# A change to a kernel

A Trainium2 kernel in raw Bass. Each change is traced through the code before it is run; then its result is given, and at the end why.

## The inputs

From the reference program:

~~~python
kernel_name = 'mk_adaln_ffn_d2_seqx_r4_870a35'
~~~

The reference program's inputs, by name, type and shape:

~~~text
x: float32 [4, 512, 512]
fside_BxSxS_0: float32 [4, 512, 512]
cond_512: float32 [4, 128]
L0_cond_w: float32 [512]
L0_cond_u: float32 [512]
L0_ffn_gate_w: float32 [16, 512]
L0_ffn_w1: float32 [16, 352, 512]
L0_ffn_w2: float32 [16, 512, 352]
L0_ffn_w3: float32 [16, 352, 512]
L0_ffn_sw1: float32 [704, 512]
L0_ffn_sw2: float32 [512, 704]
L0_ffn_sw3: float32 [704, 512]
L1_cond_w: float32 [512]
L1_cond_u: float32 [512]
L1_ffn_w1: float32 [2048, 512]
L1_ffn_b1: float32 [2048]
L1_ffn_ln_g: float32 [2048]
L1_ffn_ln_b: float32 [2048]
L1_ffn_w2: float32 [512, 2048]
L1_ffn_b2: float32 [512]
~~~

## The kernel

This version passes the check below. Parts that the changes do not touch are left out, as marked.

~~~python
from contextlib import ExitStack
import concourse.bass as bass
from concourse import mybir
P = 128
F32 = mybir.dt.float32
F32R = mybir.dt.float32r
BF16 = mybir.dt.bfloat16
I32 = mybir.dt.int32
ALU = mybir.AluOpType
ACT = mybir.ActivationFunctionType
AX_X = mybir.AxisListType.X
B, T, C = 4, 512, 512
CK = C // P
TT = T // P
NT = B * TT
E, TOPK = 16, 2
F = 352
FT = 3
SF = 704
SFT = 6
INNER = 2048
IK = INNER // P
NBLK = (B * T * TOPK + E * (P - 1)) // P
# ... lines 24 to 28 left out
def ds(i, n=1):
    return bass.ds(i, n)
def f32(ap):
    return ap.bitcast(F32)
def build(nc, xT, kT, x, cond, wu, gate, sw13, sw2, w13, w2, w1p, w2p, b1, lng, lnb, b2, out,
          xslots, yslots, yshared, upto=5):
    with ExitStack() as ctx:
# ... lines 36 to 38 left out
        def region(nbytes):
            at = top[0]
            top[0] += nbytes + (-nbytes % 32)
            return at
        def at(name, shape, dt, offset):
            return nc.alloc_sbuf_tensor_at(name, shape, dt, offset=offset)
# ... lines 45 to 49 left out
        def place(offset, tensors):
            got = []
            for name, shape, dt in tensors:
                got.append(at(name, shape, dt, offset))
                offset += size(shape, dt) + (-size(shape, dt) % 64)
            return got, offset
# ... lines 56 to 60 left out
        decay = keep("decay", [P, 2, B, CK], F32)
        wu_sb = keep("wu_sb", [P, 4, CK], F32)
        probs = keep("probs", [P, NT, E], F32)
# ... lines 64 to 68 left out
        turn = keep("turn", [1, NBLK + 1], I32)
        unit_out = keep("unit_out", [P, B, CK], F32)
        unit_u = keep("unit_u", [P, B, CK], F32)
        wscale = keep("wscale", [P, 2], F32)
        A = region(2 * 4 * (2 * CK * SF + SFT * C))
        Bx = region(2 * 2 * CK * T * 4)
        Ch = region(2 * SFT * T * 4)
        D = region(NT * C * 4)
        W = region(40960)
        Y = region(2 * C * 4)
        assert top[0] <= nc.sbuf_usable_end, (top[0], nc.sbuf_usable_end)
# ... lines 80 to 95 stand in the diff
        class Sems:
            def __init__(self, ctx_, tag):
                self.ctx, self.tag, self.made = ctx_, tag, {}
            def __getitem__(self, name):
                if name not in self.made:
                    self.made[name] = self.ctx.enter_context(nc.semaphore(f"{self.tag}_{name}"))
                return self.made[name]
        with ExitStack() as st:
            s = Sems(st, "c")
            (cond_sb, ea, tf, dfac, ofac), _ = place(A, [
                ("cond_sb", [P, B], F32), ("ea", [P, 2, CK], F32), ("tf", [P, B], F32), ("dfac", [P, B], F32),
# ... lines 107 to 110 left out
            def _(sp):
                sp.dma_start(cond_sb[:], cond).then_inc(s["small_in"], 16)
                sp.dma_start(wu_sb[:], wu).then_inc(s["small_in"], 16)
# ... lines 114 to 123 left out
            def _(pe):
                pe.wait_ge(s["small_in"], 32)
                pe.wait_ge(s["tables"], 1)
                pe.matmul(ps_c[:, 0:B], ones[:], cond_sb[:], start=True, stop=True).then_inc(s["cond_sum"], 1)
            @block.scalar
            def _(act):
                act.wait_ge(s["small_in"], 32)
                wv = wu_sb[:].rearrange("p (l k) c -> p l k c", k=2)[:, :, 0, :]
                act.activation(ea[:], wv, ACT.Exp).then_inc(s["exp_w"], 1)
                act.wait_ge(s["exp_w"], 1)
                act.activation(ea[:], ea[:], ACT.Exp, scale=-1.0).then_inc(s["exp_w"], 1)
                act.wait_ge(s["cond_sum"], 1)
                act.activation(tf[:], ps_c[:, 0:B], ACT.Exp, scale=-1.0).then_inc(s["exp_s"], 1)
            @block.vector
            def _(dve):
# ... lines 139 to 141 left out
                dve.reciprocal(tf[:], tf[:]).then_inc(s["tf"], 1)
                dve.wait_ge(s["tf"], 2)
                dve.tensor_scalar(dfac[:], tf[:], 0.5, 0.5, ALU.mult, ALU.add).then_inc(s["tf"], 1)
                dve.tensor_scalar(ofac[:], tf[:], 0.2, 0.8, ALU.mult, ALU.add).then_inc(s["tf"], 1)
                dve.wait_ge(s["tf"], 3)
                dve.wait_ge(s["exp_w"], 2)
                for b in range(B):
                    dve.tensor_scalar(decay[:, :, b, :], ea[:], dfac[:, b:b + 1], None, ALU.mult).then_inc(s["decay"], 1)
# ... lines 150 to 200 stand in the diff
                for j in range(2):
                    dve.tensor_tensor_scan(bw[:, j, ::-1], d.to_broadcast([P, T]), ev[:, p, j, ::-1], 0.0,
                                           ALU.mult, ALU.add).then_inc(s["step"], 1)
                dve.wait_ge(s["step"], steps * u + 4)
                dve.scalar_tensor_tensor(out=fw[:, :, 0:T - 1], in0=bw[:, :, 1:T], scalar=d, in1=fw[:, :, 0:T - 1],
                                         op0=ALU.mult, op1=ALU.add).then_inc(s["step"], 1)
                dve.wait_ge(s["uv_ready"], u + 1)
# ... lines 208 to 227 stand in the diff
            return
# ... lines 229 to 236 stand in the diff
                ("s2h", [P, SFT, C], F32R), ("s2l", [P, SFT, C], F32R)])
            (xh, xl), _ = place(Bx, [("xh", [P, 2, CK, T], F32R), ("xl", [P, 2, CK, T], F32R)])
            (hh, hl), _ = place(Ch, [("hh", [P, SFT, T], F32R), ("hl", [P, SFT, T], F32R)])
            stage = at("stage", [P, 4, SF], F32, D + 8 * C * 4)
# ... lines 241 to 248 stand in the diff
            ps_y = st.enter_context(nc.psum_tensor("ps_y", [P, 2, C], F32))
            ps_lg = ps_l[:, 0:TT * E].rearrange("p (t e) -> p t e", e=E)
            block = st.enter_context(nc.Block())
            pieces = [(sw13[w, c], s13h[:, w, c], s13l[:, w, c], P, SF) for w in range(2) for c in range(CK)]
            for f in range(SFT):
                rows = min(P, SF - f * P)
                pieces.append((sw2[f * P:f * P + rows], s2h[0:rows, f], s2l[0:rows, f], rows, C))
# ... lines 256 to 288 stand in the diff
            def _(pool):
# ... lines 290 to 451 stand in the diff
                        r = rows_of(f)
                        hi, lo = hh[0:r, f, t * P:(t + 1) * P], hl[0:r, f, t * P:(t + 1) * P]
                        for i, (l_, r_) in enumerate(((hi, s2h[0:r, f]), (hi, s2l[0:r, f]), (lo, s2h[0:r, f]))):
                            last = pe.matmul(ps_y[:, t % 2], l_, r_, start=(f == 0 and i == 0),
# ... lines 456 to 480 stand in the diff
            s = Sems(st, "r")
            NW = 2 * NPIECE
            (raw,), _ = place(A, [("raw", [P, NW, PIECE], F32)])
            tables, end = place(Ch, [
                ("below", [P, P], BF16), ("ones_b", [P, P], BF16), ("mask", [P, NT, E], BF16),
                ("index16", [P, E], F32), ("full", [P, NT], F32), ("block_no", [1, NBLK + 1], F32),
                ("top", [P, NT], F32), ("cand", [P, NT, E], F32), ("chosen", [P, TOPK, NT, E], F32),
                ("rank", [P, NT, E], F32), ("many", [P, E, NT], F32), ("blocks", [P, E], F32),
                ("ends", [P, E], F32), ("first", [P, E], F32), ("slotf", [P, TOPK, NT], F32),
                ("count", [P, E], F32), ("past", [1, NBLK + 1, E], F32), ("owner", [1, NBLK + 1], F32),
                ("change", [1, NBLK + 1], F32), ("changes", [1, NBLK + 1], F32),
# ... lines 492 to 496 left out
            ps_r = st.enter_context(nc.psum_tensor("ps_r", [P, NT, E], F32))
            ps_n = st.enter_context(nc.psum_tensor("ps_n", [P, 512], F32))
# ... lines 499 to 505 left out
            def _(pool):
# ... lines 507 to 517 left out
                for t in range(NT):
                    for k in range(TOPK):
                        pool.indirect_dma_start(
                            xslots, bass.IndirectOffsetOnAxis(ap=slot[:, k, t:t + 1], axis=0),
                            tok[:, t], None).then_inc(s["scattered"], 16)
                pool.wait_ge(s["scattered"], 16 * NT * TOPK)
            @block.scalar
            def _(act):
                act.wait_ge(s["centred"], 1)
                act.activation(probs[:], probs[:], ACT.Exp).then_inc(s["exped"], 1)
# ... lines 528 to 533 left out
                for m in range(NW):
                    act.wait_ge(s["rounded"], m + 1)
                    wq = (w1q if m < NPIECE else w2q)[:, m % NPIECE]
                    act.activation(wq, raw[:, m], ACT.Copy, bias=-ROUND).then_inc(s["ternary"], 1)
            @block.tensor
            def _(pe):
# ... lines 540 to 542 left out
                for t in range(NT - 1):
                    last = pe.matmul(ps_r[:, t + 1:NT], ones_b[:], mask[:, t].unsqueeze(1).to_broadcast([P, NT - 1 - t, E]),
                                     start=False, stop=t == NT - 2, skip_group_check=True)
                for t in range(NT):
                    last = pe.matmul(ps_n[:, 0:E], ones_b[:], mask[:, t], start=t == 0, stop=t == NT - 1)
# ... lines 548 to 617 left out
        with ExitStack() as st:
# ... lines 619 to 627 left out
            (rawu, rawd, rows_in, hid, gatev, ah, al, bh, bl, ev, uv, fw, bw), end = place(Ch, [
# ... lines 629 to 634 left out
                ("fw1", [P, 2, T], F32), ("bw1", [P, 2, T], F32)])
            assert end <= W, (end, W)
            (k_in,), end = place(W + 32768, [("k_in1", [P, 2, T], F32)])
            assert end <= Y
            ps_x = st.enter_context(nc.psum_tensor("ps_x", [P, CK, P], F32))
            ps_h = st.enter_context(nc.psum_tensor("ps_h", [P, 4, P], F32))
            ps_1 = st.enter_context(nc.psum_tensor("ps_1", [P, 512], F32))
            ps_3 = st.enter_context(nc.psum_tensor("ps_3", [P, 512], F32))
            ps_o = st.enter_context(nc.psum_tensor("ps_o", [P, 2, C], F32))
            block = st.enter_context(nc.Block())
            decay1 = decay[:, 1].rearrange("p b c -> p (b c)")
# ... lines 646 to 652 stand in the diff
            def every_block(eng, body):
                R = 2 * PER
                for i in range(R):
                    body(i, i % 2, i // PER, i % PER)
                with eng.Fori(1, NBLK // R) as j:
                    for i in range(R):
                        body(R * j + i, i % 2, 2 * j + i // PER, i % PER)
                for i in range(R * (NBLK // R), NBLK):
                    body(i, i % 2, i // PER, i % PER)
            def is_first(i):
                return type(i) is int and i == 0
# ... lines 664 to 674 left out
            def _(sp):
                def weights(i, before):
                    e = sp.value_load(block_expert[0:1, ds(i)], min_val=0, max_val=E - 1)
                    for j in range(NU):
                        if not is_first(i):
                            sp.wait_ge(*lo_count(before, j))
                        sp.dma_start(rawu[:, j], w13[ds(e), j].rearrange("a p n -> p (a n)")).then_inc(s[f"wu_in{j}"], 16)
                    for j in range(ND):
                        if not is_first(i):
                            sp.wait_ge(s["pool_lo"], NG * before + NU - NV + j + 1)
                        sp.dma_start(rawd[0:rows(j), j], w2[ds(e), j * P:j * P + rows(j)].rearrange("a p n -> p (a n)")).then_inc(s[f"wd_in{j}"], 16)
# ... lines 686 to 689 left out
            def _(pool):
                def split(i, n):
                    for j in range(NV, NU):
                        pool.wait_ge(s["wu_hi"], NU * n + j + 1)
                        pool.tensor_tensor(buffer(wul, n, j), rawu[:, j], f32(buffer(wuh, n, j)), ALU.subtract).then_inc(s["pool_lo"], 1)
                    for j in range(ND):
                        r = rows(j)
                        pool.wait_ge(s["wd_hi"], ND * n + j + 1)
                        pool.tensor_tensor(buffer(wdl, n, j)[0:r], rawd[0:r, j], f32(buffer(wdh, n, j)[0:r]), ALU.subtract).then_inc(s["pool_lo"], 1)
# ... lines 699 to 702 left out
            def _(act):
                def rows_load(i, p, first):
                    if not first:
                        act.wait_ge(s["x_turned"], i - 1)
                    act.dma_start(rows_in[:, p], xslots[ds(i * P, P)]).then_inc(s[f"rows_in{p}"], 16)
                def k_load(u, p, first):
                    if not first:
                        act.wait_ge(s["uv_ready"], u - 1)
                    act.dma_start(k_in[:, p], k_units[ds(u)].rearrange("a p t -> p (a t)")).then_inc(s[f"k_in{p}"], 16)
# ... lines 712 to 726 left out
                def evict(i, p):
                    act.wait_ge(s["down_done"], i + 2)
                    if type(i) is not int or i >= 2:
                        act.wait_ge(s[f"y_out{p}"], 8 * (i - p))
                    act.activation(y_sb[:, p], ps_o[:, p], ACT.Copy).then_inc(s["y_evicted"], 1)
                    act.wait_ge(s["y_evicted"], i + 1)
                    act.dma_start(yslots[ds(i * P, P)], y_sb[:, p]).then_inc(s[f"y_out{p}"], 16)
# ... lines 734 to 739 left out
                def split_down(i, n):
                    for j in range(ND):
                        r = rows(j)
                        act.wait_ge(s[f"wd_in{j}"], 16 * (n + 1))
                        if j == 0 and not is_first(i):
                            act.wait_ge(s["down_done"], i)
                        act.activation(buffer(wdh, n, j)[0:r], rawd[0:r, j], ACT.Copy).then_inc(s["wd_hi"], 1)
                def body(i, p, u, part):
# ... lines 748 to 760 left out
                    act.wait_ge(s["up_done"], i + 2)
# ... lines 762 to 781 left out
                act.wait_ge(s["y_out0"], 16 * ((NBLK + 1) // 2))
                act.wait_ge(s["y_out1"], 16 * (NBLK // 2))
            @block.vector
            def _(dve):
                def a_lo(i, p):
                    dve.wait_ge(s["a_hi"], i + 1)
                    dve.tensor_tensor(al[:, p], ps_x[:], f32(ah[:, p]), ALU.subtract).then_inc(s["a_lo"], 1)
                def b_lo(i):
                    dve.wait_ge(s["b_hi"], i + 1)
                    dve.tensor_tensor(bl[:], ps_h[:, 0:FT], f32(bh[:]), ALU.subtract).then_inc(s["b_lo"], 1)
                def hidden(i):
                    dve.wait_ge(s["silu"], i + 1)
                    if not is_first(i):
                        dve.wait_ge(s["h_turned"], i)
                    dve.tensor_tensor(hid[:, 0:F], gatev[:], ps_3[:, 0:F], ALU.mult).then_inc(s["hidden"], 1)
                def w_lo(i, n):
                    for j in range(NV):
                        dve.wait_ge(s["wu_hi"], NU * n + j + 1)
# ... lines 800 to 805 stand in the diff
                def scan(u, to, j, back):
                    d = decay1[:, ds(u)].to_broadcast([P, T])
                    o, i_ = (to[:, j, ::-1], ev[:, j, ::-1]) if back else (to[:, j], ev[:, j])
                    dve.tensor_tensor_scan(o, d, i_, 0.0, ALU.mult, ALU.add).then_inc(s["step"], 1)
                def early(u, p, part):
                    if part == 0:
                        dve.wait_ge(s["exped"], 2 * u + 1)
                        dve.tensor_tensor(ev[:, 0], ev[:, 1], k_in[:, p], ALU.mult).then_inc(s["ev_ready"], 1)
                        scan(u, fw, 1, False)
                        dve.wait_ge(s["ev_ready"], u + 1)
                        scan(u, fw, 0, False)
                    if part == 1:
                        scan(u, bw, 0, True)
# ... lines 819 to 827 stand in the diff
                    if part == 1:
                        dve.wait_ge(s["exped"], 2 * u + 2)
                        dve.tensor_tensor(uv[:, 0], uv[:, 1], k_in[:, p], ALU.mult).then_inc(s["uv_ready"], 1)
                        dve.wait_ge(s["uv_ready"], u + 1)
                        dve.wait_ge(s["step"], STEPS * u + 5)
                        dve.tensor_tensor(fw[:], fw[:], uv[:], ALU.add).then_inc(s["step"], 1)
# ... lines 834 to 845 stand in the diff
                        changed = dve.value_load(fresh[0:1, ds(i + 1)], min_val=0, max_val=1)
                        n = dve.value_load(turn[0:1, ds(i + 1)], min_val=0, max_val=E - 1)
                    if not is_first(i):
                        b_lo(i - 1)
                    if not is_last(i):
# ... lines 851 to 853 left out
                    if part == 0 and not is_first(u):
# ... lines 855 to 858 left out
                dve.memset(hid[:, F:FT * P], 0.0).then_inc(s["up_done"], 1)
                dve.memset(hid[:, 0:F], 0.0).then_inc(s["down_done"], 1)
# ... lines 861 to 868 left out
            def _(pe):
                def turn_x(i, p):
# ... lines 871 to 873 left out
                    for c in range(CK):
                        last = pe.transpose(ps_x[:, c], rows_in[:, p, c * P:(c + 1) * P], ident[:])
                    last.then_inc(s["x_turned"], 1)
                def turn_h(i):
                    pe.wait_ge(s["hidden"], i + 1)
                    if not is_first(i):
                        pe.wait_ge(s["b_lo"], i)
                    for f in range(FT):
                        last = pe.transpose(ps_h[:, f], hid[:, f * P:(f + 1) * P], ident[:])
                    last.then_inc(s["h_turned"], 1)
                def up(i, p, n):
                    pe.wait_ge(s["a_lo"], i + 1)
                    for c in range(CK):
                        pe.wait_ge(*lo_count(n, c))
                        for w, ps in enumerate((ps_1, ps_3)):
                            hi, lo = (buffer(v, n, c)[:, w * F:(w + 1) * F] for v in (wuh, wul))
                            for k, (l_, r_) in enumerate(((ah, hi), (ah, lo), (al, hi))):
                                last = pe.matmul(ps[:, 0:F], l_[:, p, c], r_, start=(c == 0 and k == 0),
                                                 stop=(c == CK - 1 and k == 2))
                    last.then_inc(s["up_done"], 1)
                def down(i, p, n):
                    pe.wait_ge(s["b_lo"], i + 1)
                    pe.wait_ge(s["pool_lo"], NG * n + NG)
                    if type(i) is not int or i >= 2:
                        pe.wait_ge(s["y_evicted"], i - 1)
                    for f in range(FT):
                        r = rows(f)
                        hi, lo = (buffer(v, n, f)[0:r] for v in (wdh, wdl))
                        for k, (l_, r_) in enumerate(((bh, hi), (bh, lo), (bl, hi))):
                            last = pe.matmul(ps_o[:, p], l_[0:r, f], r_, start=(f == 0 and k == 0),
                                             stop=(f == FT - 1 and k == 2))
                    last.then_inc(s["down_done"], 1)
# ... lines 906 to 927 left out
        (alpha, quant1, ssq, amax1, half, minus1, consts), _ = place(Y, [
            ("alpha", [P, NT], F32), ("quant1", [P, NT], F32), ("ssq", [P, NT], F32),
            ("amax1", [P, NT], F32), ("half", [P, NT], F32), ("minus1", [P, NT], F32),
            ("consts", [P, 6], F32)])
        with ExitStack() as st:
# ... lines 933 to 938 left out
            ps_r = st.enter_context(nc.psum_tensor("ps_r4", [P, 2, CK, P], F32))
# ... lines 940 to 960 left out
            def _(pe):
                for t in range(NT):
                    wait(pe, s["mixed"], t - 1)
                    for c in range(CK):
                        last = pe.transpose(ps_r[:, t % 2, c], ratio[:, CK * (t // TT) + c, (t % TT) * P:(t % TT + 1) * P], ident[:])
# ... lines 966 to 985 left out
                    dve.tensor_tensor(z1[:, t], sig[:, t % 2], ps_r[:, t % 2].rearrange("p c n -> p (c n)"), ALU.mult).then_inc(s["mixed"], 1)
# ... lines 987 to 1015 left out
        with ExitStack() as st:
# ... lines 1017 to 1028 left out
            ps_q = st.enter_context(nc.psum_tensor("ps_q", [P, CK, P], BF16))
            ps_i = st.enter_context(nc.psum_tensor("ps_i", [P, INNER], F32))
            ps_k = st.enter_context(nc.psum_tensor("ps_k", [P, 2, IK // 2, P], BF16))
            ps_z = st.enter_context(nc.psum_tensor("ps_z", [P, C], F32))
# ... lines 1033 to 1100 left out
            def _(act):
                def step(t, p):
                    if there(t + 1):
                        wait(act, s["xq"], t + 1)
                        act.activation(moved1[:], z1[:, ds(t + 1)].rearrange("p a n -> p (a n)"), ACT.Copy, bias=ROUND,
                                       scale=quant1[:, ds(t + 1)]).then_inc(s["moved1"], 1)
# ... lines 1107 to 1179 left out
            def _(pe):
                def step(t, p):
                    if there(t + 1):
                        pe.wait_ge(s["xq"], t + 2)
                        wait(pe, s["xqT"], t + 1)
                        for c in range(CK):
                            last = pe.transpose(ps_q[:, c], xq[:, c * P:(c + 1) * P], ident_b[:])
# ... lines 1187 to 1189 left out
                        for n in range(INNER // C):
                            for c in range(CK):
                                last = pe.matmul(ps_i[:, n * C:(n + 1) * C], xqT[:, 1 - p, c],
                                                 w1q[:, 2 * c + n // 2, (n % 2) * C:(n % 2 + 1) * C], start=c == 0, stop=c == CK - 1)
                        last.then_inc(s["up_done"], 1)
                    if there(t - 1):
                        pe.wait_ge(s["hq"], t)
                        wait(pe, s["hqT"], t - 1)
                        for k in range(IK):
                            last = pe.transpose(ps_k[:, k // 8, k % 8], hq[:, k * P:(k + 1) * P], ident_b[:])
# ... lines 1200 to 1202 left out
                        for k in range(IK):
                            last = pe.matmul(ps_z[:], hqT[:, k], w2q[:, k // 2, (k % 2) * C:(k % 2 + 1) * C],
# ... lines 1205 to 1243 left out
    args.append(nc.dram_tensor("xslots", (SLOTS, C), F32, kind="Internal").ap())
    args.append(nc.dram_tensor("yslots", (SLOTS, C), F32, kind="Internal").ap())
    args.append(nc.dram_tensor("yshared", (NT, P, C), F32, kind="Internal").ap())
# ... lines 1247 to 1249 left out
~~~

## The check

Each version is built for the chip and then run in the instruction-level simulator with its race detector on. The run must end, and the outputs must be finite and agree with the reference within bounds. A version can fail by a data race, a semaphore race, a deadlock, NaN or inf, wrong values, a read of memory that it has not written, or a refusal by the build. The simulator fills memory that was never written with NaN and refuses most reads of bytes that still belong to an earlier tile.

## Change 1, to the kernel above

~~~diff
--- before.py
+++ after.py
@@ -80,16 +80,6 @@
         ratio = at("ratio", [P, B * CK, T], F32, Bx)
         (w1q, w2q), _ = place(W, [("w1q", [P, NPIECE, PIECE], BF16), ("w2q", [P, NPIECE, PIECE], BF16)])
         y_sb = at("y_sb", [P, 2, C], F32, Y)
-        def wkv_buffers(tag, at_):
-            bufs, _ = place(at_, [
-                (f"k_in{tag}", [P, 2, T], F32),
-                (f"x_in{tag}", [P, 2, T], F32),
-                (f"ev{tag}", [P, 2, 2, T], F32),
-                (f"uv{tag}", [P, 2, 2, T], F32),
-                (f"fw{tag}", [P, 2, T], F32),
-                (f"bw{tag}", [P, 2, T], F32),
-                (f"mixed{tag}", [P, 2, T], F32)])
-            return bufs
         def wait(eng, sem, value):
             if type(value) is not int or value > 0:
                 eng.wait_ge(sem, value)
@@ -150,51 +140,45 @@
                 dve.wait_ge(s["tf"], 4)
                 dve.tensor_copy(unit_out[:], ofac[:].unsqueeze(2).to_broadcast([P, B, CK])).then_inc(s["decay"], 1)
                 dve.tensor_copy(unit_u[:], wu_sb[:, 3].unsqueeze(1).to_broadcast([P, B, CK])).then_inc(s["decay"], 1)
-        def wkv(layer, s, bufs):
+        NUNIT = CK * B
+        def wkv(s, bufs):
             k_in, x_in, ev, uv, fw, bw, mixed = bufs
-            with_x = layer == 0
-            def load(sp, b, c, first):
-                p = c % 2
-                u = CK * b + c
-                if not first:
-                    sp.wait_ge(s["uv_ready"], u - 1)
-                sp.dma_start(k_in[:, p], kT[ds(b), c].rearrange("a p t -> p (a t)")).then_inc(s[f"k_in{p}"], 16)
-                if with_x:
-                    if not first:
-                        sp.wait_ge(s["mixed_ready"], u - 1)
-                    sp.dma_start(x_in[:, p], xT[ds(b), c].rearrange("a p t -> p (a t)")).then_inc(s[f"x_in{p}"], 16)
-            def landed(b, c):
-                return 16 * (2 * b + c // 2 + 1)
-            def prep_dve(dve, b, c):
-                p = c % 2
-                dve.wait_ge(s[f"k_in{p}"], landed(b, c))
+            def load(sp, u):
+                b, c, p = u // CK, u % CK, u % 2
+                wait(sp, s["uv_ready"], u - 1)
+                sp.dma_start(k_in[:, p], kT[b, c]).then_inc(s[f"k_in{p}"], 16)
+                wait(sp, s["mixed_ready"], u - 1)
+                sp.dma_start(x_in[:, p], xT[b, c]).then_inc(s[f"x_in{p}"], 16)
+            def landed(u):
+                return 16 * (u // 2 + 1)
+            def prep_dve(dve, u):
+                p = u % 2
+                dve.wait_ge(s[f"k_in{p}"], landed(u))
                 dve.tensor_scalar(ev[:, p, 1], k_in[:, p], 30.0, None, ALU.min).then_inc(s["k_clipped"], 1)
-                dve.tensor_scalar(uv[:, p, 1], k_in[:, p], wu_sb[:, 2 * layer + 1, c:c + 1], 30.0,
+                dve.tensor_scalar(uv[:, p, 1], k_in[:, p], wu_sb[:, 1, u % CK:u % CK + 1], 30.0,
                                   ALU.add, ALU.min).then_inc(s["uk_clipped"], 1)
-            def prep_act(act, b, c):
-                p, u = c % 2, CK * b + c
+            def prep_act(act, u):
+                p = u % 2
                 act.wait_ge(s["k_clipped"], u + 1)
                 act.activation(ev[:, p, 1], ev[:, p, 1], ACT.Exp).then_inc(s["ek_ready"], 1)
                 act.wait_ge(s["uk_clipped"], u + 1)
                 act.activation(uv[:, p, 1], uv[:, p, 1], ACT.Exp).then_inc(s["eu_ready"], 1)
-                if with_x:
-                    act.wait_ge(s[f"x_in{p}"], landed(b, c))
-                    act.activation(x_in[:, p], x_in[:, p], ACT.Exp, scale=-1.0).then_inc(s["ex"], 1)
-                    act.wait_ge(s["ex"], 2 * u + 1)
-                    act.activation(x_in[:, p], x_in[:, p], ACT.Copy, bias=1.0).then_inc(s["ex"], 1)
-            def prep_pool(pool, b, c):
-                p, u = c % 2, CK * b + c
+                act.wait_ge(s[f"x_in{p}"], landed(u))
+                act.activation(x_in[:, p], x_in[:, p], ACT.Exp, scale=-1.0).then_inc(s["ex"], 1)
+                act.wait_ge(s["ex"], 2 * u + 1)
+                act.activation(x_in[:, p], x_in[:, p], ACT.Copy, bias=1.0).then_inc(s["ex"], 1)
+            def prep_pool(pool, u):
+                p = u % 2
                 pool.wait_ge(s["ek_ready"], u + 1)
                 pool.tensor_tensor(ev[:, p, 0], ev[:, p, 1], k_in[:, p], ALU.mult).then_inc(s["ev_ready"], 1)
                 pool.wait_ge(s["eu_ready"], u + 1)
                 pool.tensor_tensor(uv[:, p, 0], uv[:, p, 1], k_in[:, p], ALU.mult).then_inc(s["uv_ready"], 1)
-            def mix_dve(dve, b, c, first):
-                p, u = c % 2, CK * b + c
-                d = decay[:, layer, ds(b), c]
+            def mix_dve(dve, u):
+                b, c, p = u // CK, u % CK, u % 2
+                d = decay[:, 0, b, c:c + 1]
                 steps = 8
                 dve.wait_ge(s["ev_ready"], u + 1)
-                if not (first and c == 0):
-                    dve.wait_ge(s["mixed_ready"], u)
+                wait(dve, s["mixed_ready"], u)
                 for j in range(2):
                     dve.tensor_tensor_scan(fw[:, j], d.to_broadcast([P, T]), ev[:, p, j], 0.0,
                                            ALU.mult, ALU.add).then_inc(s["step"], 1)
@@ -208,20 +192,15 @@
                 dve.wait_ge(s["step"], steps * u + 5)
                 dve.tensor_tensor(fw[:], fw[:], uv[:, p], ALU.add).then_inc(s["step"], 1)
                 dve.wait_ge(s["step"], steps * u + 6)
-                if with_x:
-                    dve.wait_ge(s["ex"], 2 * u + 2)
-                    dve.scalar_tensor_tensor(out=fw[:, 1], in0=fw[:, 1], scalar=1e-8, in1=x_in[:, p],
-                                             op0=ALU.max, op1=ALU.mult).then_inc(s["step"], 1)
-                else:
-                    dve.tensor_scalar(fw[:, 1], fw[:, 1], 1e-8, None, ALU.max).then_inc(s["step"], 1)
+                dve.wait_ge(s["ex"], 2 * u + 2)
+                dve.scalar_tensor_tensor(out=fw[:, 1], in0=fw[:, 1], scalar=1e-8, in1=x_in[:, p],
+                                         op0=ALU.max, op1=ALU.mult).then_inc(s["step"], 1)
                 dve.wait_ge(s["step"], steps * u + 7)
                 dve.reciprocal(fw[:, 1], fw[:, 1]).then_inc(s["step"], 1)
                 dve.wait_ge(s["step"], steps * u + 8)
-                if not first:
-                    dve.wait_ge(s["mixed_read" if with_x else "turned"], u - 1)
-                    if with_x:
-                        dve.wait_ge(s["x_lo"], u - 1)
-                dve.scalar_tensor_tensor(out=mixed[:, p], in0=fw[:, 0], scalar=unit_out[:, ds(b), c], in1=fw[:, 1],
+                wait(dve, s["mixed_read"], u - 1)
+                wait(dve, s["x_lo"], u - 1)
+                dve.scalar_tensor_tensor(out=mixed[:, p], in0=fw[:, 0], scalar=unit_out[:, b, c:c + 1], in1=fw[:, 1],
                                          op0=ALU.mult, op1=ALU.mult).then_inc(s["mixed_ready"], 1)
             return load, prep_dve, prep_act, prep_pool, mix_dve
         if upto < 1:
@@ -229,8 +208,14 @@
         tok = at("tok", [P, NT, C], F32, D)
         with ExitStack() as st:
             s = Sems(st, "m")
-            bufs = wkv_buffers("0", W)
-            load, prep_dve, prep_act, prep_pool, mix_dve = wkv(0, s, bufs)
+            bufs, _ = place(W, [
+                ("k_in", [P, 2, T], F32), ("x_in", [P, 2, T], F32),
+                ("ev", [P, 2, 2, T], F32),
+                ("uv", [P, 2, 2, T], F32),
+                ("fw", [P, 2, T], F32),
+                ("bw", [P, 2, T], F32),
+                ("mixed", [P, 2, T], F32)])
+            load, prep_dve, prep_act, prep_pool, mix_dve = wkv(s, bufs)
             mixed = bufs[-1]
             (s13h, s13l, s2h, s2l), _ = place(A, [
                 ("s13h", [P, 2, CK, SF], F32R), ("s13l", [P, 2, CK, SF], F32R),
@@ -241,8 +226,8 @@
             zero = at("zero", [P, C], F32, Ch)
             gate_sb = at("gate_sb", [P, CK, E], F32, top[0])
             hbase = top[0] + CK * E * 4
-            (th, hf), hend = place(hbase, [("th", [P, T], F32), ("hf", [P, T], F32)])
-            assert hend <= nc.sbuf_usable_end, (hend, nc.sbuf_usable_end)
+            hf = at("hf", [P, 2, T], F32, hbase)
+            th = at("th", [P, 2, T], F32, Y)
             ps_t = st.enter_context(nc.psum_tensor("ps_t", [P, TT, P], F32))
             ps_l = st.enter_context(nc.psum_tensor("ps_l", [P, 512], F32))
             ps_u = st.enter_context(nc.psum_tensor("ps_u", [P, 2, 2, T], F32))
@@ -256,33 +241,29 @@
             cut = [0, 4, 8, 12, len(pieces)]
             def rows_of(f):
                 return min(P, SF - f * P)
+            def tiles_of(b, c):
+                return (2 * c, 2 * c + 1) if b and 2 * c < SFT else ()
             @block.sync
             def _(sp):
                 sp.dma_start(gate_sb[:], gate).then_inc(s["gate_in"], 16)
-                load(sp, 0, 0, True)
-                load(sp, 0, 1, True)
+                load(sp, 0)
+                load(sp, 1)
                 for n, (src, _, _, rows, cols) in enumerate(pieces):
                     if n >= 4:
                         sp.wait_ge(s["piece_lo"], n - 3)
                     sp.dma_start(stage[0:rows, n % 4, 0:cols], src).then_inc(s[f"piece_in{n % 4}"], 16)
-                    if n == 5:
-                        load(sp, 0, 2, False)
-                    if n == 9:
-                        load(sp, 0, 3, False)
-                def store(b, t):
-                    y = TT * b + t
-                    sp.wait_ge(s["y_evicted"], y + 1)
-                    sp.dma_start(yshared[ds(y)].rearrange("a p n -> p (a n)"), y_sb[:, t % 2]).then_inc(s[f"y_out{t % 2}"], 16)
+                    if n in (3, 7, 11):
+                        load(sp, n // 4 + 2)
                 sp.wait_ge(s["zero"], 1)
                 sp.dma_start(xslots.rearrange("(n p) c -> p n c", p=P),
                              zero[:].unsqueeze(1).to_broadcast([P, NBLK, C])).then_inc(s["cleared"], 16)
-                with sp.Fori(1, B) as b:
-                    for c in range(CK):
-                        load(sp, b, c, False)
+                for b in range(1, B + 1):
+                    for u in range(max(CK * b, 5), min(CK * (b + 1), NUNIT)):
+                        load(sp, u)
                     for t in range(TT):
-                        store(b - 1, t)
-                for t in range(TT):
-                    store(B - 1, t)
+                        y = TT * (b - 1) + t
+                        sp.wait_ge(s["y_evicted"], y + 1)
+                        sp.dma_start(yshared[y], y_sb[:, t % 2]).then_inc(s[f"y_out{t % 2}"], 16)
                 for p in range(2):
                     sp.wait_ge(s[f"y_out{p}"], 16 * NT // 2)
             @block.gpsimd
@@ -290,162 +271,134 @@
                 def x_lo(b, c):
                     u = CK * b + c
                     pool.wait_ge(s["x_hi"], u + 1)
-                    pool.tensor_tensor(xl[:, ds(b % 2), c].rearrange("p a t -> p (a t)"), mixed[:, c % 2],
-                                       f32(xh[:, ds(b % 2), c].rearrange("p a t -> p (a t)")), ALU.subtract).then_inc(s["x_lo"], 1)
+                    pool.tensor_tensor(xl[:, b % 2, c], mixed[:, c % 2], f32(xh[:, b % 2, c]), ALU.subtract).then_inc(s["x_lo"], 1)
                 def h_lo(b, f):
                     n = SFT * b + f
                     r = rows_of(f)
                     pool.wait_ge(s["h_hi"], n + 1)
-                    pool.tensor_tensor(hl[0:r, f], hf[0:r], f32(hh[0:r, f]), ALU.subtract).then_inc(s["h_lo"], 1)
+                    pool.tensor_tensor(hl[0:r, f], hf[0:r, f % 2], f32(hh[0:r, f]), ALU.subtract).then_inc(s["h_lo"], 1)
                 pool.memset(zero[:], 0.0).then_inc(s["zero"], 1)
-                prep_pool(pool, 0, 0)
-                for c in range(CK):
-                    if c + 1 < CK:
-                        prep_pool(pool, 0, c + 1)
-                    for n in range(cut[c], cut[c + 1]):
-                        _, hi, lo, rows, cols = pieces[n]
-                        pool.wait_ge(s["piece_hi"], n + 1)
-                        pool.tensor_tensor(lo, stage[0:rows, n % 4, 0:cols], f32(hi), ALU.subtract).then_inc(s["piece_lo"], 1)
-                    x_lo(0, c)
-                with pool.Fori(1, B) as b:
-                    prep_pool(pool, b, 0)
+                prep_pool(pool, 0)
+                prep_pool(pool, 1)
+                for b in range(B + 1):
                     for c in range(CK):
-                        if c + 1 < CK:
-                            prep_pool(pool, b, c + 1)
-                        if c > 0:
-                            h_lo(b - 1, 2 * c - 2)
-                            h_lo(b - 1, 2 * c - 1)
-                        x_lo(b, c)
-                for f in range(SFT):
-                    h_lo(B - 1, f)
+                        if b < B:
+                            x_lo(b, c)
+                        if CK * b + c + 2 < NUNIT:
+                            prep_pool(pool, CK * b + c + 2)
+                        for n in range(cut[c], cut[c + 1]) if b == 0 else ():
+                            _, hi, lo, rows, cols = pieces[n]
+                            pool.wait_ge(s["piece_hi"], n + 1)
+                            pool.tensor_tensor(lo, stage[0:rows, n % 4, 0:cols], f32(hi), ALU.subtract).then_inc(s["piece_lo"], 1)
+                        for f in tiles_of(b, c):
+                            h_lo(b - 1, f)
             @block.scalar
             def _(act):
-                def x_hi(b, c, first):
+                def x_hi(b, c):
                     u = CK * b + c
                     act.wait_ge(s["mixed_ready"], u + 1)
-                    if not first:
-                        act.wait_ge(s["up_done"], SFT * (b - 1))
-                    act.activation(xh[:, ds(b % 2), c].rearrange("p a t -> p (a t)"), mixed[:, c % 2], ACT.Copy).then_inc(s["x_hi"], 1)
+                    wait(act, s["up_done"], SFT * (b - 1))
+                    act.activation(xh[:, b % 2, c], mixed[:, c % 2], ACT.Copy).then_inc(s["x_hi"], 1)
                     act.wait_ge(s["turned"], u + 1)
-                    act.activation(tok[:, ds(TT * b, TT), c * P:(c + 1) * P], ps_t[:], ACT.Copy).then_inc(s["tok_ready"], 1)
-                def hidden(b, f, first):
+                    act.activation(tok[:, TT * b:TT * (b + 1), c * P:(c + 1) * P], ps_t[:], ACT.Copy).then_inc(s["tok_ready"], 1)
+                def tanh(b, f):
                     n = SFT * b + f
                     r = rows_of(f)
                     act.wait_ge(s["up_done"], n + 1)
-                    act.activation(th[0:r], ps_u[0:r, f % 2, 0], ACT.Tanh, scale=0.5).then_inc(s["tanh"], 1)
+                    if f < 2:
+                        wait(act, s[f"y_out{f}"], 16 * 2 * b)
+                    act.activation(th[0:r, f % 2], ps_u[0:r, f % 2, 0], ACT.Tanh, scale=0.5).then_inc(s["tanh"], 1)
+                def h_hi(b, f):
+                    n = SFT * b + f
+                    r = rows_of(f)
                     act.wait_ge(s["hidden"], n + 1)
-                    if not first:
-                        act.wait_ge(s["down_done"], TT * b)
-                    act.activation(hh[0:r, f], hf[0:r], ACT.Copy).then_inc(s["h_hi"], 1)
-                def evict(b, t, first):
+                    wait(act, s["down_done"], TT * b)
+                    act.activation(hh[0:r, f], hf[0:r, f % 2], ACT.Copy).then_inc(s["h_hi"], 1)
+                def evict(b, t):
                     y = TT * b + t
                     act.wait_ge(s["down_done"], y + 1)
-                    if not first:
-                        act.wait_ge(s[f"y_out{t % 2}"], 16 * (2 * b + t // 2))
+                    wait(act, s[f"y_out{t % 2}"], 16 * (2 * b + t // 2))
                     act.activation(y_sb[:, t % 2], ps_y[:, t % 2], ACT.Copy).then_inc(s["y_evicted"], 1)
-                prep_act(act, 0, 0)
-                for c in range(CK):
-                    if c + 1 < CK:
-                        prep_act(act, 0, c + 1)
-                    for n in range(cut[c], cut[c + 1]):
-                        _, hi, _, rows, cols = pieces[n]
-                        act.wait_ge(s[f"piece_in{n % 4}"], 16 * (n // 4 + 1))
-                        act.activation(hi, stage[0:rows, n % 4, 0:cols], ACT.Copy).then_inc(s["piece_hi"], 1)
-                    x_hi(0, c, True)
-                def batch(b, first):
-                    prep_act(act, b, 0)
+                prep_act(act, 0)
+                prep_act(act, 1)
+                for b in range(B + 1):
                     for c in range(CK):
-                        if c + 1 < CK:
-                            prep_act(act, b, c + 1)
-                        if c > 0:
-                            hidden(b - 1, 2 * c - 2, first)
-                            hidden(b - 1, 2 * c - 1, first)
-                        x_hi(b, c, first)
-                    for t in range(TT):
-                        evict(b - 1, t, first and t < 2)
-                act.wait_ge(s["cleared"], 16)
-                batch(1, True)
-                with act.Fori(2, B) as b:
-                    batch(b, False)
-                for f in range(SFT):
-                    hidden(B - 1, f, False)
-                for t in range(TT):
-                    evict(B - 1, t, False)
+                        if b < B:
+                            x_hi(b, c)
+                        if CK * b + c + 2 < NUNIT:
+                            prep_act(act, CK * b + c + 2)
+                        for n in range(cut[c], cut[c + 1]) if b == 0 else ():
+                            _, hi, _, rows, cols = pieces[n]
+                            act.wait_ge(s[f"piece_in{n % 4}"], 16 * (n // 4 + 1))
+                            act.activation(hi, stage[0:rows, n % 4, 0:cols], ACT.Copy).then_inc(s["piece_hi"], 1)
+                        if b == 1 and c == 0:
+                            act.wait_ge(s["cleared"], 16)
+                        for f in tiles_of(b, c):
+                            tanh(b - 1, f)
+                        for f in tiles_of(b, c):
+                            h_hi(b - 1, f)
+                        if b and c == CK - 1:
+                            for t in range(TT):
+                                evict(b - 1, t)
             @block.vector
             def _(dve):
-                def hidden(b, f, first):
+                def hidden(b, f):
                     n = SFT * b + f
                     r = rows_of(f)
                     dve.wait_ge(s["tanh"], n + 1)
-                    dve.scalar_tensor_tensor(out=th[0:r], in0=th[0:r], scalar=1.0, in1=ps_u[0:r, f % 2, 0],
+                    dve.scalar_tensor_tensor(out=th[0:r, f % 2], in0=th[0:r, f % 2], scalar=1.0, in1=ps_u[0:r, f % 2, 0],
                                              op0=ALU.add, op1=ALU.mult).then_inc(s["silu"], 1)
                     dve.wait_ge(s["silu"], n + 1)
-                    if not first:
-                        dve.wait_ge(s["h_lo"], n)
-                    dve.scalar_tensor_tensor(out=hf[0:r], in0=th[0:r], scalar=0.5, in1=ps_u[0:r, f % 2, 1],
+                    wait(dve, s["h_lo"], n - 1)
+                    dve.scalar_tensor_tensor(out=hf[0:r, f % 2], in0=th[0:r, f % 2], scalar=0.5, in1=ps_u[0:r, f % 2, 1],
                                              op0=ALU.mult, op1=ALU.mult).then_inc(s["hidden"], 1)
-                def logits(b):
-                    dve.wait_ge(s["mixed_read"], CK * (b + 1))
-                    dve.tensor_copy(probs[:, ds(TT * b, TT), :], ps_lg).then_inc(s["logits_read"], 1)
-                prep_dve(dve, 0, 0)
-                for c in range(CK):
-                    if c + 1 < CK:
-                        prep_dve(dve, 0, c + 1)
-                    mix_dve(dve, 0, c, c < 2)
-                logits(0)
-                def batch(b, first):
-                    prep_dve(dve, b, 0)
+                prep_dve(dve, 0)
+                prep_dve(dve, 1)
+                mix_dve(dve, 0)
+                for b in range(B + 1):
                     for c in range(CK):
-                        if c + 1 < CK:
-                            prep_dve(dve, b, c + 1)
-                        if c > 0:
-                            hidden(b - 1, 2 * c - 2, first and c == 1)
-                            hidden(b - 1, 2 * c - 1, False)
-                        mix_dve(dve, b, c, False)
-                    logits(b)
-                batch(1, True)
-                with dve.Fori(2, B) as b:
-                    batch(b, False)
-                for f in range(SFT):
-                    hidden(B - 1, f, False)
+                        u = CK * b + c
+                        if u + 2 < NUNIT:
+                            prep_dve(dve, u + 2)
+                        if u + 1 < NUNIT:
+                            mix_dve(dve, u + 1)
+                        for f in tiles_of(b, c):
+                            hidden(b - 1, f)
+                        if c == CK - 1 and b < B:
+                            dve.wait_ge(s["mixed_read"], u + 1)
+                            dve.tensor_copy(probs[:, TT * b:TT * (b + 1), :], ps_lg).then_inc(s["logits_read"], 1)
             @block.tensor
             def _(pe):
-                def turn(b, c, first_unit, first_batch):
+                def turn(b, c):
                     u = CK * b + c
                     m = mixed[:, c % 2]
                     pe.wait_ge(s["mixed_ready"], u + 1)
-                    if not first_unit:
-                        pe.wait_ge(s["tok_ready"], u)
+                    wait(pe, s["tok_ready"], u)
                     for t in range(TT):
                         last = pe.transpose(ps_t[:, t], m[:, t * P:(t + 1) * P], ident[:])
                     last.then_inc(s["turned"], 1)
-                    if c == 0 and not first_batch:
-                        pe.wait_ge(s["logits_read"], b)
+                    if c == 0:
+                        wait(pe, s["logits_read"], b)
                     for t in range(TT):
                         last = pe.matmul(ps_lg[:, t], m[:, t * P:(t + 1) * P], gate_sb[:, c], start=(c == 0 and t == 0),
                                          stop=(c == CK - 1 and t == TT - 1), skip_group_check=True)
-                        if t == TT - 1:
-                            last.then_inc(s["mixed_read"], 1)
-                def up(b, f, first):
+                    last.then_inc(s["mixed_read"], 1)
+                def up(b, f):
                     n = SFT * b + f
                     r = rows_of(f)
-                    if f % 2 == 0 and not first:
-                        pe.wait_ge(s["hidden"], n)
+                    wait(pe, s["hidden"], n - 1)
                     if f == 0:
                         pe.wait_ge(s["x_lo"], CK * (b + 1))
                     for w in range(2):
                         for c in range(CK):
                             hi, lo = s13h[:, w, c, f * P:f * P + r], s13l[:, w, c, f * P:f * P + r]
-                            rh = xh[:, ds(b % 2), c].rearrange("p a t -> p (a t)")
-                            rl = xl[:, ds(b % 2), c].rearrange("p a t -> p (a t)")
-                            for i, (l_, r_) in enumerate(((hi, rh), (hi, rl), (lo, rh))):
-                                last = pe.matmul(ps_u[0:r, f % 2, w], l_, r_, start=(c == 0 and i == 0),
+                            for i, (l_, r_) in enumerate(((hi, xh), (hi, xl), (lo, xh))):
+                                last = pe.matmul(ps_u[0:r, f % 2, w], l_, r_[:, b % 2, c], start=(c == 0 and i == 0),
                                                  stop=(c == CK - 1 and i == 2))
                     last.then_inc(s["up_done"], 1)
-                def down(b, t, first):
+                def down(b, t):
                     y = TT * b + t
-                    if not first:
-                        pe.wait_ge(s["y_evicted"], y - 1)
+                    wait(pe, s["y_evicted"], y - 1)
                     if t == 0:
                         pe.wait_ge(s["h_lo"], SFT * (b + 1))
                     for f in range(SFT):
@@ -456,25 +409,17 @@
                                              stop=(f == SFT - 1 and i == 2))
                     last.then_inc(s["down_done"], 1)
                 pe.wait_ge(s["gate_in"], 16)
-                for c in range(CK):
-                    turn(0, c, c == 0, True)
-                pe.wait_ge(s["piece_lo"], len(pieces))
-                def batch(b, first):
+                for b in range(B + 1):
                     for c in range(CK):
-                        turn(b, c, False, False)
-                        if c < CK - 1:
-                            up(b - 1, 2 * c, first and c == 0)
-                            up(b - 1, 2 * c + 1, first and c == 0)
-                        else:
+                        if b < B:
+                            turn(b, c)
+                        if b == 1 and c == 0:
+                            pe.wait_ge(s["piece_lo"], len(pieces))
+                        for f in tiles_of(b, c):
+                            up(b - 1, f)
+                        if b and c == CK - 1:
                             for t in range(TT):
-                                down(b - 1, t, first and t < 2)
-                batch(1, True)
-                with pe.Fori(2, B) as b:
-                    batch(b, False)
-                for f in range(SFT):
-                    up(B - 1, f, False)
-                for t in range(TT):
-                    down(B - 1, t, False)
+                                down(b - 1, t)
         if upto < 2:
             return
         with ExitStack() as st:
@@ -646,7 +591,6 @@
             out1 = unit_out[:].rearrange("p b c -> p (b c)")
             u1 = unit_u[:].rearrange("p b c -> p (b c)")
             k_units = kT.rearrange("b c p t -> (b c) p t")
-            NUNIT = B * CK
             assert PER * NUNIT >= NBLK > PER * (NUNIT - 1)
             def rows(j):
                 return min(P, F - j * P)
@@ -800,6 +744,8 @@
                         dve.tensor_tensor(buffer(wul, n, j), rawu[:, j], f32(buffer(wuh, n, j)), ALU.subtract).then_inc(s["vec_lo"], 1)
                 STEPS = 8
                 def clip(u, p):
+                    if not is_first(u):
+                        dve.wait_ge(s["step"], STEPS * (u - 1) + 6)
                     dve.wait_ge(s[f"k_in{p}"], 8 * (u - p) + 16)
                     dve.tensor_scalar(ev[:, 1], k_in[:, p], 30.0, None, ALU.min).then_inc(s["clipped"], 1)
                     dve.tensor_scalar(uv[:, 1], k_in[:, p], u1[:, ds(u)], 30.0, ALU.add, ALU.min).then_inc(s["clipped"], 1)
@@ -819,9 +765,8 @@
                         dve.wait_ge(s["step"], STEPS * u + 4)
                         dve.scalar_tensor_tensor(out=fw[:, :, 0:T - 1], in0=bw[:, :, 1:T], scalar=decay1[:, ds(u)],
                                                  in1=fw[:, :, 0:T - 1], op0=ALU.mult, op1=ALU.add).then_inc(s["step"], 1)
-                    if part == 2:
-                        dve.wait_ge(s["step"], STEPS * u + 7)
-                        dve.reciprocal(fw[:, 1], fw[:, 1]).then_inc(s["step"], 1)
+                    if part == 2 and (type(u) is not int or u < NUNIT - 1):
+                        clip(u + 1, 1 - p)
                 def late(u, p, part):
                     if part == 0:
                         scan(u, bw, 1, True)
@@ -834,12 +779,12 @@
                         dve.wait_ge(s["step"], STEPS * u + 6)
                         dve.tensor_scalar(fw[:, 1], fw[:, 1], 1e-8, None, ALU.max).then_inc(s["step"], 1)
                     if part == 2:
+                        dve.wait_ge(s["step"], STEPS * u + 7)
+                        dve.reciprocal(fw[:, 1], fw[:, 1]).then_inc(s["step"], 1)
                         dve.wait_ge(s["step"], STEPS * u + 8)
                         dve.scalar_tensor_tensor(out=ratio[:, ds(u)].rearrange("p a t -> p (a t)"), in0=fw[:, 0],
                                                  scalar=out1[:, ds(u)], in1=fw[:, 1],
                                                  op0=ALU.mult, op1=ALU.mult).then_inc(s["ratio"], 1)
-                        if type(u) is not int or u < NUNIT - 1:
-                            clip(u + 1, 1 - p)
                 def body(i, p, u, part):
                     pu = (p - part) % 2
                     if not is_last(i):
~~~

### Trace

1. The hunks, in the diff's order.
   - `wkv_buffers` goes. Its seven tensors are placed at W, inline, without tags.
   - `wkv` now takes a static unit `u`, with `b = u // CK`, `c = u % CK`, `p = u % 2`. The waits keep the names `uv_ready`, `mixed_ready`, `mixed_read`, `x_lo`.
   - `hf` becomes [P,2,T] at `hbase`. `th` becomes [P,2,T] at Y, beside `y_sb`.
   - sync: loads 2, 3, 4 sit in the piece loop, then one loop over b does loads and stores.
   - gpsimd, scalar, vector and tensor: Fori loops are unrolled to `range(B + 1)`, units are prepared two ahead, and tiles are paired by `tiles_of`.
   - Expert phase: `NUNIT` moves up. `clip` gains a step wait and moves to `early` part 2, and the reciprocal moves to `late` part 2.

2. Space and operands. At W: k_in 4096, x_in 4096, ev 8192, uv 8192, fw, bw and mixed 4096 each, 36864 of 40960. `hf` takes 2*512*4 = 4096, the bytes that `th` and `hf` took together. `th` at Y takes 4096 of 4096. `decay[:, 0, b, c:c + 1]` and `unit_out[:, b, c:c + 1]` are [P,1] scalars. PSUM: ps_t 1, ps_l 1, ps_u 4, ps_y 2, eight banks. All fit.

3. Can `th` overwrite `y_sb` while a store reads it? Both cover Y, and slot f%2 matches slot t%2. `tanh` for f < 2 runs `wait(act, s[f"y_out{f}"], 16 * 2 * b)`. For tiles of batch 1 that is 32, both stores of that parity from batch 0. Conversely, `evict` waits for `down_done`, `down` waits for `h_lo >= 6(b+1)`, and `h_lo` follows `h_hi`, which follows `hidden`, the last reader of `th`. Ordered both ways.

4. Reuse of `hf` and `ps_u`. Tile n=2 writes hf slot 0 after `h_lo >= 1`, when gpsimd has finished tile 0. gpsimd's wait for `h_hi` covers the scalar read too. `up` for n=2 waits `hidden >= 1`, when both banks of tile 0 have been read; n=3 waits for 2. The pair `tanh 0, tanh 1, h_hi 0, h_hi 1` on scalar matches the vector order: hidden 1 needs tanh 2 and `h_lo >= 0`. Closed.

5. Reuse of `mixed`. `mix_dve(u)` waits `mixed_read >= u - 1` and `x_lo >= u - 1`. For u=2 each is 1, so unit 0 has been read by tensor and gpsimd, and by scalar through `x_hi`. Closed.

6. Are units loaded in time while the pieces run? `pieces` has 8 + 6 = 14 entries, cut = 0, 4, 8, 12, 14. `if n in (3, 7, 11): load(sp, n // 4 + 2)` gives units 2, 3, 4.
   - Load 2 needs `mixed_ready >= 1`; `mix_dve(dve, 0)` is issued before the loop and needs only unit 0.
   - Load 3 needs 2: vector at b=0, c=0 preps 2, then mixes 1. Piece 7 needs `piece_lo >= 4`, from gpsimd's c=0, after its prep of unit 2.
   - Load 4 needs 3: vector at c=1 preps 3, mixes 2.
   - Pieces 12 and 13 need `piece_lo` 9 and 10, from gpsimd at c=2, whose prep 4 uses load 4.
   
   No cycle here.

7. The sync loop afterwards: `for u in range(max(CK * b, 5), min(CK * (b + 1), NUNIT))`. At b=1 this is range(5, 8): units 5, 6, 7. Load 5 needs `mixed_ready >= 4` (mix 3 at vector c=2), load 6 needs 5 (mix 4 at c=3), load 7 needs 6 (mix 5 at b=1, c=0, after prep 6). All are issued. Then come the four stores of batch 0, the first after `sp.wait_ge(s["y_evicted"], y + 1)` with y=0. Only at b=2 does range(8, 12) issue load 8.

8. Does any engine need unit 8 before batch 0 is evicted? Vector at b=1: c=0 has u=4, preps 6, mixes 5, hidden tiles 0, 1. c=1 has u=5, preps 7, mixes 6, hidden tiles 2, 3. c=2 has u=6, and `if u + 2 < NUNIT: prep_dve(dve, u + 2)` gives `prep_dve(dve, 8)` first. It waits `k_in0 >= landed(8)` = 16*(8//2+1) = 80. Parity 0 loads issued so far are units 0, 2, 4, 6, which give 64. Vector blocks until sync issues load 8.

9. Can `y_evicted` reach 1 with vector blocked there? `evict(0, 0)` on scalar sits at b=1, c=3 and waits `down_done >= 1`. `down(0, 0)` on tensor sits at b=1, c=3, after `turn(1, 3)`, which waits `mixed_ready >= 8`. The eighth increment is mix 7, issued on vector at c=2 directly after `prep_dve(dve, 8)`. At the block, mixes 0 to 6 are done, so `mixed_ready` is 7. Independently, `down` waits `h_lo >= 6`, which needs hidden tiles 4 and 5, also behind prep 8 on vector. Scalar is stuck too: at c=2 `prep_act(act, 8)` waits `k_clipped >= 9`, produced by that same prep.

10. Could another line issue load 8? The only loads are 0 and 1 at the start, 2 to 4 in the piece loop, and the ranges of step 7. The whole mixing block for sync is printed. The loop is closed: sync holds load 8 behind `y_evicted >= 1`; vector holds mix 7 and tiles 4, 5 behind load 8; tensor holds `down` behind both; scalar holds the eviction behind `down`. The counts are static, so timing does not change it.

11. The expert phase briefly. `clip(u + 1)` now waits `step >= 8u + 6`, the count after the add that last reads `uv`, issued in `late` part 1; `early` part 2 comes in a later part, so that wait can be met. `early`'s surrounding call order is partly left out. The reciprocal keeps its wait on step 8u + 7. This phase is not reached anyway.

12. Weighing. The new aliases of Y and the doubled `hf` are ordered, and no race shows before the stall. The certain fault is the load of unit 8 placed after the stores of batch 0 while vector prepares two units ahead. The run is expected to stop in the mixing block with vector waiting for `k_in0` to reach 80 and sync waiting for `y_evicted` to reach 1: a deadlock.

Verdict before the run: it deadlocks (chance of passing: 2 in 100).

### Result

The version deadlocked.

~~~text
DeadlockException: Deadlock detected!
simulate(): machine quiescent with 31 timeline(s) still parked — deadlock:
  core 0 I-1034: parked on SemWait { wait: SyncWait { sync_type: semaphore, id: 109, ant_name: Some("m_k_in0"), wait_mode: sem_ge_imm, wait_value: Some(80), wait_reg: None }, receive_overhead_ns: 7 }
  core 0 I-1567: parked on SemWait { wait: SyncWait { sync_type: semaphore, id: 110, ant_name: Some("m_mixed_ready"), wait_mode: sem_ge_imm, wait_value: Some(8), wait_reg: None }, receive_overhead_ns: 12 }
  core 0 I-215: parked on SemWait { wait: SyncWait { sync_type: semaphore, id: 121, ant_name: Some("m_y_evicted"), wait_mode: sem_ge_imm, wait_value: Some(1), wait_reg: None }, receive_overhead_ns: 0 }
  core 0 I-366: parked on SemWait { wait: SyncWait { sync_type: semaphore, id: 124, ant_name: Some("m_ek_ready"), wait_mode: sem_ge_imm, wait_value: Some(9), wait_reg: None }, receive_overhead_ns: 35 }
[cut]
~~~

## Trying a fix

Step 10 found this loop: I-1034 waits for `m_k_in0` to reach 80, I-1567 for `m_mixed_ready` 8, I-215 for `m_y_evicted` 1 and I-366 for `m_ek_ready` 9. Sync must issue loads through unit 4b+5 before the stores of batch b-1.

~~~diff
--- before.py
+++ after.py
@@ -259,5 +259,5 @@
                              zero[:].unsqueeze(1).to_broadcast([P, NBLK, C])).then_inc(s["cleared"], 16)
                 for b in range(1, B + 1):
-                    for u in range(max(CK * b, 5), min(CK * (b + 1), NUNIT)):
+                    for u in range(5 if b == 1 else CK * b + 2, min(CK * (b + 1) + 2, NUNIT)):
                         load(sp, u)
                     for t in range(TT):
~~~

The ranges become units 5 to 9, 10 to 13, 14 to 15 and none, so each unit loads once. Load 9 needs `mixed_ready` 8, which mix 7 supplies before any eviction; load 10 is first needed in the next batch, after the stores of batch 0 can finish. Existing slot waits still guard the buffers. The main risk is the expert phase, which the first run never reached: the moved `clip` and reciprocal meet left-out callers there. Chance of passing: 84 in 100.

The patched version passed the check.

The run confirms the new load ranges and the expert phase as moved; no run tested a hunk alone, and the patched version was not run on a chip. The patch cures the fault and keeps preparation two ahead, and load 10 still stands behind all four stores of batch 0. "Step 10 found this loop" is too wide: that step names no gpsimd wait, and `ek_ready` 9 hangs on the ring.

## Why change 1 failed

The deciding rule comes from the code: a wait on a queue holds the lines behind it, and a ring of such waits cannot open. Before the change, preparation ran one unit ahead within a batch, and sync loaded all of batch b before storing batch b-1. The counts are fixed, so a chip would hang as well (not run); the Trainium skill lists unsatisfiable semaphore waits as a cause of hangs.

The trace in hindsight. The forecast was right. Steps 7 to 9 decided it, and their numbers recount. The trace did not name the gpsimd wait for `ek_ready` 9; step 9 gives the `k_clipped` 9 wait that keeps it from being met. Step 11 rests partly on left-out lines for the order of the `early` and `late` calls. The first run did not test the expert phase, nor the later reuse of Y and `hf`. The patched version ran through both and passed, and no second fault showed.

To carry over. When preparation moves further ahead of use, check that the load queue moved ahead as well: for each batch, compare the last unit loaded before the first store wait with the highest unit that the compute queues prepare before they produce that store's data.
